# DLRM tower: sharing the one-hot construction between the Vector and Scalar engines, and reordering the last tile's transposes, pair products and MLP layers

A Trainium2 kernel in raw Bass, reviewed for correctness before it was run.

## The reference

~~~python
import numpy as np
import jax
import jax.numpy as jnp
def _softmax(x, axis=-1):
    return jax.nn.softmax(x, axis=axis)
def _gelu(x):
    return jax.nn.gelu(x, approximate=True)
def _silu(x):
    return jax.nn.silu(x)
def _sigmoid(x):
    return jax.nn.sigmoid(x)
def _layernorm(x, axis=-1, eps=1e-05):
    m = jnp.mean(x, axis=axis, keepdims=True)
    v = jnp.var(x, axis=axis, keepdims=True)
    return (x - m) / jnp.sqrt(v + eps)
def _scatter_add(tgt, idx, src, axis=0):
    return tgt.at[idx].add(src)
def _segment_sum(src, seg, n):
    return jax.ops.segment_sum(src, seg, n)
kernel_name = 'mk_dlrm_tower_d1_rec_r8_7775a5'
def setup_inputs(seed: int=0):
    np.random.seed(seed)
    _w = jnp.asarray
    def _rec_inputs():
        import jax
        import jax.numpy as jnp
        _tk = jax.random.key(seed)
        ids = jnp.stack([jax.random.randint(jax.random.fold_in(_tk, 200 + f), (512,), 0, v, jnp.int32) for f, v in enumerate([125000, 12500, 12500, 12500, 1250, 1250, 1250, 1250, 1000, 12500, 1000, 1000, 1000, 1250, 12500, 1250, 1000, 1250, 1250, 12500, 12500, 12500, 1000, 1000, 1000, 1000])], axis=1)
        tbl_0 = 0.05 * jax.random.normal(jax.random.fold_in(_tk, 500 + 0), (125000, 128), jnp.float32)
        tbl_1 = 0.05 * jax.random.normal(jax.random.fold_in(_tk, 500 + 1), (12500, 128), jnp.float32)
        tbl_2 = 0.05 * jax.random.normal(jax.random.fold_in(_tk, 500 + 2), (12500, 128), jnp.float32)
        tbl_3 = 0.05 * jax.random.normal(jax.random.fold_in(_tk, 500 + 3), (12500, 128), jnp.float32)
        tbl_4 = 0.05 * jax.random.normal(jax.random.fold_in(_tk, 500 + 4), (1250, 128), jnp.float32)
        tbl_5 = 0.05 * jax.random.normal(jax.random.fold_in(_tk, 500 + 5), (1250, 128), jnp.float32)
        tbl_6 = 0.05 * jax.random.normal(jax.random.fold_in(_tk, 500 + 6), (1250, 128), jnp.float32)
        tbl_7 = 0.05 * jax.random.normal(jax.random.fold_in(_tk, 500 + 7), (1250, 128), jnp.float32)
        tbl_8 = 0.05 * jax.random.normal(jax.random.fold_in(_tk, 500 + 8), (1000, 128), jnp.float32)
        tbl_9 = 0.05 * jax.random.normal(jax.random.fold_in(_tk, 500 + 9), (12500, 128), jnp.float32)
        tbl_10 = 0.05 * jax.random.normal(jax.random.fold_in(_tk, 500 + 10), (1000, 128), jnp.float32)
        tbl_11 = 0.05 * jax.random.normal(jax.random.fold_in(_tk, 500 + 11), (1000, 128), jnp.float32)
        tbl_12 = 0.05 * jax.random.normal(jax.random.fold_in(_tk, 500 + 12), (1000, 128), jnp.float32)
        tbl_13 = 0.05 * jax.random.normal(jax.random.fold_in(_tk, 500 + 13), (1250, 128), jnp.float32)
        tbl_14 = 0.05 * jax.random.normal(jax.random.fold_in(_tk, 500 + 14), (12500, 128), jnp.float32)
        tbl_15 = 0.05 * jax.random.normal(jax.random.fold_in(_tk, 500 + 15), (1250, 128), jnp.float32)
        tbl_16 = 0.05 * jax.random.normal(jax.random.fold_in(_tk, 500 + 16), (1000, 128), jnp.float32)
        tbl_17 = 0.05 * jax.random.normal(jax.random.fold_in(_tk, 500 + 17), (1250, 128), jnp.float32)
        tbl_18 = 0.05 * jax.random.normal(jax.random.fold_in(_tk, 500 + 18), (1250, 128), jnp.float32)
        tbl_19 = 0.05 * jax.random.normal(jax.random.fold_in(_tk, 500 + 19), (12500, 128), jnp.float32)
        tbl_20 = 0.05 * jax.random.normal(jax.random.fold_in(_tk, 500 + 20), (12500, 128), jnp.float32)
        tbl_21 = 0.05 * jax.random.normal(jax.random.fold_in(_tk, 500 + 21), (12500, 128), jnp.float32)
        tbl_22 = 0.05 * jax.random.normal(jax.random.fold_in(_tk, 500 + 22), (1000, 128), jnp.float32)
        tbl_23 = 0.05 * jax.random.normal(jax.random.fold_in(_tk, 500 + 23), (1000, 128), jnp.float32)
        tbl_24 = 0.05 * jax.random.normal(jax.random.fold_in(_tk, 500 + 24), (1000, 128), jnp.float32)
        tbl_25 = 0.05 * jax.random.normal(jax.random.fold_in(_tk, 500 + 25), (1000, 128), jnp.float32)
        _rk = jax.random.fold_in(_tk, 7)
        r_dense_features = -0.000520686 + 1.00062 * jax.random.normal(jax.random.fold_in(_rk, 101), (512, 128), jnp.float32)
        W_top1 = 0.0405887 * jax.random.normal(jax.random.fold_in(_tk, 801), (607, 512), jnp.float32)
        W_top2 = 0.0441942 * jax.random.normal(jax.random.fold_in(_tk, 802), (512, 256), jnp.float32)
        W_top3 = 0.0625 * jax.random.normal(jax.random.fold_in(_tk, 803), (256, 1), jnp.float32)
        b_top1 = jnp.zeros((512,), jnp.float32)
        b_top2 = jnp.zeros((256,), jnp.float32)
        return (r_dense_features, ids, tbl_0, tbl_1, tbl_2, tbl_3, tbl_4, tbl_5, tbl_6, tbl_7, tbl_8, tbl_9, tbl_10, tbl_11, tbl_12, tbl_13, tbl_14, tbl_15, tbl_16, tbl_17, tbl_18, tbl_19, tbl_20, tbl_21, tbl_22, tbl_23, tbl_24, tbl_25, W_top1, b_top1, W_top2, b_top2, W_top3)
    r_dense_features, ids, tbl_0, tbl_1, tbl_2, tbl_3, tbl_4, tbl_5, tbl_6, tbl_7, tbl_8, tbl_9, tbl_10, tbl_11, tbl_12, tbl_13, tbl_14, tbl_15, tbl_16, tbl_17, tbl_18, tbl_19, tbl_20, tbl_21, tbl_22, tbl_23, tbl_24, tbl_25, W_top1, b_top1, W_top2, b_top2, W_top3 = _rec_inputs()
    def _L0_rec_setup():
        import jax, jax.numpy as jnp
        import numpy as np
        F = 26
        key = jax.random.key(seed)
        k1, k2 = jax.random.split(key)
        B, D = (2048, 128)
        dense_features = jax.random.normal(k1, (B, D), dtype=jnp.float32)
        sparse_features = jax.random.normal(k2, (B, F, D), dtype=jnp.float32)
        return {'dense_features': dense_features, 'sparse_features': sparse_features}
    _L0_rec_all = _L0_rec_setup()
    _L0_rec_in = {k: v for k, v in _L0_rec_all.items() if k in ()}
    del _L0_rec_all
    return {'r_dense_features': r_dense_features, 'ids': ids, 'tbl_0': tbl_0, 'tbl_1': tbl_1, 'tbl_2': tbl_2, 'tbl_3': tbl_3, 'tbl_4': tbl_4, 'tbl_5': tbl_5, 'tbl_6': tbl_6, 'tbl_7': tbl_7, 'tbl_8': tbl_8, 'tbl_9': tbl_9, 'tbl_10': tbl_10, 'tbl_11': tbl_11, 'tbl_12': tbl_12, 'tbl_13': tbl_13, 'tbl_14': tbl_14, 'tbl_15': tbl_15, 'tbl_16': tbl_16, 'tbl_17': tbl_17, 'tbl_18': tbl_18, 'tbl_19': tbl_19, 'tbl_20': tbl_20, 'tbl_21': tbl_21, 'tbl_22': tbl_22, 'tbl_23': tbl_23, 'tbl_24': tbl_24, 'tbl_25': tbl_25, 'W_top1': W_top1, 'b_top1': b_top1, 'W_top2': W_top2, 'b_top2': b_top2, 'W_top3': W_top3}
def reference(r_dense_features, ids, tbl_0, tbl_1, tbl_2, tbl_3, tbl_4, tbl_5, tbl_6, tbl_7, tbl_8, tbl_9, tbl_10, tbl_11, tbl_12, tbl_13, tbl_14, tbl_15, tbl_16, tbl_17, tbl_18, tbl_19, tbl_20, tbl_21, tbl_22, tbl_23, tbl_24, tbl_25, W_top1, b_top1, W_top2, b_top2, W_top3):
    import jax
    import jax.numpy as jnp
    def _L0_rec_ref(dense_features, sparse_features):
        import jax, jax.numpy as jnp
        import numpy as np
        F = 26
        B, D = dense_features.shape
        combined = jnp.concatenate((dense_features[:, None, :], sparse_features), axis=1)
        interactions = jnp.einsum('bfd,bgd->bfg', combined, combined)
        iu, ju = jnp.triu_indices(F + 1, k=1)
        interactions_flat = interactions[:, iu, ju]
        return jnp.concatenate((dense_features, interactions_flat), axis=1)
    e = jnp.stack([tbl_0[ids[:, 0]], tbl_1[ids[:, 1]], tbl_2[ids[:, 2]], tbl_3[ids[:, 3]], tbl_4[ids[:, 4]], tbl_5[ids[:, 5]], tbl_6[ids[:, 6]], tbl_7[ids[:, 7]], tbl_8[ids[:, 8]], tbl_9[ids[:, 9]], tbl_10[ids[:, 10]], tbl_11[ids[:, 11]], tbl_12[ids[:, 12]], tbl_13[ids[:, 13]], tbl_14[ids[:, 14]], tbl_15[ids[:, 15]], tbl_16[ids[:, 16]], tbl_17[ids[:, 17]], tbl_18[ids[:, 18]], tbl_19[ids[:, 19]], tbl_20[ids[:, 20]], tbl_21[ids[:, 21]], tbl_22[ids[:, 22]], tbl_23[ids[:, 23]], tbl_24[ids[:, 24]], tbl_25[ids[:, 25]]], axis=1)
    z = _L0_rec_ref(r_dense_features, e)
    z = z.reshape(z.shape[0], -1)
    h = jnp.concatenate([z, r_dense_features], axis=1)
    h = jnp.maximum(h @ W_top1 + b_top1, 0.0)
    h = jnp.maximum(h @ W_top2 + b_top2, 0.0)
    y = h @ W_top3
    return y
_drawn_inputs = setup_inputs
def setup_inputs(seed=0):
    import zlib
    import numpy as np
    out = dict(_drawn_inputs(seed))
    spreads = {'b_top1': (0.0, 0.1), 'b_top2': (0.0, 0.1)}
    factors = {}
    for name, (base, spread) in spreads.items():
        noise = np.random.default_rng([zlib.crc32(name.encode()), seed]).standard_normal(out[name].shape)
        drawn = base * np.exp(spread * noise) if base else spread * noise
        out[name] = jnp.asarray(drawn.astype(out[name].dtype))
    for name, factor in factors.items():
        out[name] = (out[name] * factor).astype(out[name].dtype)
    return out
~~~

## The kernel before

This version passed the check below.

~~~python
import concourse.bass as bass
from concourse import mybir
from contextlib import ExitStack
BATCH = 512
DIM = 128
TABLES = 26
FEATS = TABLES + 1
ROWS = 128
TILES = BATCH // ROWS
HID1, HID2 = 512, 256
PAIRS = FEATS * (FEATS - 1) // 2
TABLE_BUFS = 3
PICKED = [8, 10, 11, 12, 16, 22, 23]
PICKS = len(PICKED)
PICK_VOCAB = 1000
PICK_CHUNKS = 8
PICK_PARTS = PICK_VOCAB // PICK_CHUNKS
PIECES = 2
GATHERED = [i for i in range(TABLES) if i not in PICKED]
FIXED = 1 + PICKS
SLOTS = [0] + [i + 1 for i in PICKED] + [i + 1 for i in GATHERED]
RING = 4
GROUP_SIZES = [4, 3, 3, 3, 2, 2, 1, 1]
GROUPS = [range(sum(GROUP_SIZES[:g]), sum(GROUP_SIZES[:g + 1])) for g in range(len(GROUP_SIZES))]
BUNCH = 16
BUNCHES = ROWS // BUNCH
USES = len(GROUPS) + BUNCHES
assert sum(GROUP_SIZES) == len(GATHERED) and USES % RING == 0 and len(GROUPS) % RING == 0
WD_AT = 2
EARLY, LATE = range(0, 4), range(4, 8)
GROUPS_AFTER_PICK = [(), (0,), (1,), (2,), (3,4), (5,), (6, 7)]
SPAN = (FEATS - 1) // 2
ROUND_CHUNKS = 3
ROUND_COLS = FEATS // ROUND_CHUNKS
ROUND_ROWS = ROUND_COLS * SPAN
PITCH = FEATS + SPAN
assert FEATS % 2 and ROUND_CHUNKS * ROUND_COLS == FEATS
STAGE_PARTS = [(0, SPAN + 1, 0, SPAN, 0), (SPAN + 1, FEATS, 1, FEATS - 1, SPAN + 1), (0, SPAN, SPAN + 1, FEATS, FEATS)]
QUADS, QUAD = 4, 32
PAIR_ROWS = FEATS - 1
QUAD_CHUNKS = -(-PAIR_ROWS // QUADS)
H1_TILES = HID1 // 128
H2_TILES = HID2 // 128
def dlrm_tower(nc, dense_t, ids, ids_picked, tables, w_dense, w_round, w_quad, b1, w2, b2, w3, pairs_dram, out):
    fp32 = mybir.dt.float32
    fp32r = mybir.dt.float32r
    i32 = mybir.dt.int32
    ALU = mybir.AluOpType
    ACT = mybir.ActivationFunctionType
    ctx = ExitStack()
    with ctx:
        def sb(name, shape, dt=fp32):
            return ctx.enter_context(nc.sbuf_tensor(name, shape, dt))
        def bank(name):
            return ctx.enter_context(nc.psum_tensor(name, [128, 512], fp32))
        def sem(name):
            return ctx.enter_context(nc.semaphore(name))
        idx = sb("idx", [ROWS, TILES, TABLES], i32)
        emb = sb("emb", [ROWS, 2, len(GATHERED), DIM])
        fixedT = sb("fixedT", [DIM, FIXED, BATCH])
        embT = sb("embT", [DIM, ROWS, FEATS])
        pick_ids = sb("pick_ids", [PICK_PARTS, PICKS, BATCH], i32)
        vocab = sb("vocab", [PICK_PARTS, PICK_CHUNKS])
        one_hot = [sb(f"one_hot{b}", [PICK_PARTS, PICK_CHUNKS, BATCH], fp32r) for b in range(2)]
        table = sb("table", [PICK_PARTS, TABLE_BUFS, PICK_CHUNKS * DIM])
        high = [sb(f"high{b}", [PICK_PARTS, PICK_CHUNKS * DIM], fp32r) for b in range(2)]
        low = [sb(f"low{b}", [PICK_PARTS, PICK_CHUNKS * DIM], fp32r) for b in range(2)]
        stage = sb("stage", [FEATS, FEATS, ROWS])
        z_round = sb("z_round", [ROUND_ROWS, TILES - 1, ROUND_CHUNKS, ROWS])
        z_quad = sb("z_quad", [128, QUAD_CHUNKS, ROWS])
        h1 = sb("h1", [128, H1_TILES, ROWS])
        h2 = sb("h2", [128, H2_TILES, ROWS])
        y = sb("y", [1, BATCH])
        wd_in2 = sb("wd_in2", [DIM, 2, HID1])
        wd_sb = sb("wd_sb", [DIM, HID1])
        w_round_sb = sb("w_round_sb", [ROUND_ROWS, ROUND_CHUNKS, HID1])
        w_quad_sb = sb("w_quad_sb", [128, QUAD_CHUNKS, HID1])
        w2_sb = sb("w2_sb", [128, H1_TILES, HID2])
        w3_sb = sb("w3_sb", [128, H2_TILES])
        b1_sb = sb("b1_sb", [128, H1_TILES])
        b2_sb = sb("b2_sb", [128, H2_TILES])
        ident = sb("ident", [128, 128])
        ring = [bank(f"ring{b}") for b in range(RING)]
        ps_h1 = [bank(f"ps_h1{b}") for b in range(2)]
        ps_h2 = [bank(f"ps_h2{m}") for m in range(H2_TILES)]
        ps_y = ps_h2[0][0:1, ROWS:2 * ROWS]
        ps_pick = ps_h2
        idx0_in = sem("idx0_in")
        idx_in = sem("idx_in")
        dense_in = sem("dense_in")
        pick_ids_in = [sem(f"pick_ids_in{i}") for i in range(PICKS)]
        table_in = [sem(f"table_in{i}") for i in range(PICKS)]
        gathered = [[sem(f"gathered{b}_{g}") for g in range(len(GROUPS))] for b in range(2)]
        wd_in = sem("wd_in")
        w_round_in = sem("w_round_in")
        w_quad_in = sem("w_quad_in")
        w2_in = sem("w2_in")
        b1_in = sem("b1_in")
        b2_in = sem("b2_in")
        w3_in = sem("w3_in")
        ident_clear = sem("ident_clear")
        ident_ready = sem("ident_ready")
        vocab_ready = sem("vocab_ready")
        z_clear = sem("z_clear")
        wd_ready = sem("wd_ready")
        high_ready = sem("high_ready")
        low_ready = sem("low_ready")
        one_hot_ready = sem("one_hot_ready")
        picked = sem("picked")
        pick_out = sem("pick_out")
        pairs_out = sem("pairs_out")
        pairs_in = sem("pairs_in")
        fixed_placed = sem("fixed_placed")
        first_placed = sem("first_placed")
        filled = sem("filled")
        emptied = [sem(f"emptied{b}") for b in range(RING)]
        h1_sum = sem("h1_sum")
        h1_ready = [sem(f"h1_ready{b}") for b in range(2)]
        h2_sum = sem("h2_sum")
        h2_ready = [sem(f"h2_ready{k}") for k in range(H2_TILES)]
        y_sum = sem("y_sum")
        y_ready = sem("y_ready")
        out_done = sem("out_done")
        block = ctx.enter_context(nc.Block())
        def group_use(t, g):
            return t * USES + g
        def bunch_use(t, i):
            return t * USES + len(GROUPS) + i
        def copy_group(eng, copy, t, g):
            eng.wait_ge(filled, group_use(t, g) + 1)
            k = len(GROUPS[g])
            src = ring[g % RING][:, 0:k * ROWS].rearrange("p (f s) -> p s f", f=k)
            first = FIXED + GROUPS[g][0]
            copy(embT[:, :, first:first + k], src).then_inc(emptied[g % RING], 1)
        def stage_bunch(eng, copy, t, i):
            eng.wait_ge(filled, bunch_use(t, i) + 1)
            src = ring[i % RING][0:FEATS, 0:BUNCH * FEATS].rearrange("p (s g) -> p g s", g=FEATS)
            copy(stage[:, :, i * BUNCH:(i + 1) * BUNCH], src).then_inc(emptied[i % RING], 1)
        def place_bunch(eng, copy, i):
            eng.wait_ge(filled, bunch_use(TILES - 1, i) + 1)
            src = ring[i % RING][0:PAIR_ROWS, 0:BUNCH * FEATS].rearrange("p (s g) -> p g s", g=FEATS)
            for j in range(QUADS):
                cols = src[:, 1 + j::QUADS, :]
                last = copy(z_quad[QUAD * j:QUAD * j + PAIR_ROWS, 0:cols.shape[1], i * BUNCH:(i + 1) * BUNCH], cols)
            last.then_inc(emptied[i % RING], 1)
        @block.sync
        def _(sp):
            ids_v = ids.rearrange("(t p) f -> p t f", p=ROWS)
            sp.dma_start(idx[:, 0, :], ids_v[:, 0, :]).then_inc(idx0_in, 16)
            sp.dma_start(fixedT[:, 0, :], dense_t).then_inc(dense_in, 16)
            for i in range(1, PICKS):
                if i >= 2:
                    sp.wait_ge(high_ready, i - 1)
                if i >= TABLE_BUFS:
                    sp.wait_ge(low_ready, i - TABLE_BUFS + 1)
                if i == WD_AT:
                    sp.dma_start(idx[:, 1:TILES, :], ids_v[:, 1:TILES, :]).then_inc(idx_in, 16)
                    sp.dma_start(wd_in2[:, :, :], w_dense).then_inc(wd_in, 16)
                sp.dma_start(pick_ids[:, i, :], ids_picked[i:i + 1, :].to_broadcast([PICK_PARTS, BATCH])
                             ).then_inc(pick_ids_in[i], 16)
                sp.dma_start(table[:, i % TABLE_BUFS, :], tables[PICKED[i]].rearrange("(p c) d -> p (c d)", c=PICK_CHUNKS)
                             ).then_inc(table_in[i], 16)
            sp.wait_ge(high_ready, PICKS - 1)
            sp.dma_start(b1_sb[:, :], b1).then_inc(b1_in, 16)
            sp.dma_start(b2_sb[:, :], b2).then_inc(b2_in, 16)
            sp.dma_start(w3_sb[:, :], w3).then_inc(w3_in, 16)
            sp.dma_start(w_round_sb[:, :, :], w_round).then_inc(w_round_in, 16)
            sp.dma_start(w2_sb[:, :, :], w2.rearrange("(k p) n -> p k n", p=128)).then_inc(w2_in, 16)
            def turn_pairs(t):
                for b in range(RING):
                    sp.wait_ge(emptied[b], (t + 1) * (USES // RING))
                for f, f_end, g, g_end, row in STAGE_PARTS:
                    to = pairs_dram[t, 0:FEATS * PITCH, :].rearrange("(g f) s -> f g s", f=PITCH)
                    sp.dma_start(to[row:row + f_end - f, g:g_end, :], stage[f:f_end, g:g_end, :]).then_inc(pairs_out, 16)
                sp.wait_ge(pairs_out, (t + 1) * (16 * len(STAGE_PARTS)))
                turned = pairs_dram[t, :, :].rearrange("(g r) s -> g r s", r=PITCH + 1)
                if t:
                    sp.wait_ge(pairs_in, t * (16 * ROUND_CHUNKS))
                for c in range(ROUND_CHUNKS):
                    sp.dma_start(z_round[:, t, c, :], turned[c * ROUND_COLS:(c + 1) * ROUND_COLS, 1:SPAN + 1, :]
                                 ).then_inc(pairs_in, 16)
            turn_pairs(0)
            sp.dma_start(w_quad_sb[:, :, :], w_quad).then_inc(w_quad_in, 16)
            for t in range(1, TILES - 1):
                turn_pairs(t)
            sp.wait_ge(y_ready, TILES)
            sp.dma_start(out.rearrange("b o -> o b"), y[:, :]).then_inc(out_done, 16)
            sp.wait_ge(out_done, 16)
        @block.gpsimd
        def _(pool):
            nc.gpsimd.memset(ident[:, :], 0.0).then_inc(ident_clear, 1)
            nc.gpsimd.iota(vocab[:, :], [[1, PICK_CHUNKS]], base=0, channel_multiplier=PICK_CHUNKS,
                           allow_small_or_imprecise_dtypes=True).then_inc(vocab_ready, 1)
            pool.wait_ge(ident_clear, 1)
            nc.gpsimd.affine_select(out=ident[:, :], in_=ident[:, :], compare_op=ALU.not_equal, fill=1.0,
                                    base=0, pattern=[[-1, 128]], channel_multiplier=1).then_inc(ident_ready, 1)
            nc.gpsimd.memset(z_quad[:, :, :], 0.0).then_inc(z_clear, 1)
            pool.wait_ge(idx0_in, 16)
            for t in range(TILES):
                if t == 1:
                    pool.wait_ge(idx_in, 16)
                for g, feats in enumerate(GROUPS):
                    if t >= 2:
                        pool.wait_ge(filled, group_use(t - 2, g) + 1)
                    for k in feats:
                        i = GATHERED[k]
                        pool.indirect_dma_start(emb[:, t % 2, k, :], None, tables[i],
                                                bass.IndirectOffsetOnAxis(idx[:, t, i:i + 1], 0)
                                                ).then_inc(gathered[t % 2][g], 16)
        @block.tensor
        def _(pe):
            def transpose_group(t, g):
                pe.wait_ge(gathered[t % 2][g], (t // 2 + 1) * (16 * len(GROUPS[g])))
                if t or g >= RING:
                    pe.wait_ge(emptied[g % RING], t * (USES // RING) + g // RING)
                for n, k in enumerate(GROUPS[g]):
                    last = nc.tensor.transpose(ring[g % RING][:, n * ROWS:(n + 1) * ROWS], emb[:, t % 2, k, :], ident[:, :])
                last.then_inc(filled, 1)
            def pick_table(i):
                pe.wait_ge(high_ready, i + 1)
                if i >= 2:
                    pe.wait_ge(pick_out, i - 1)
                for n, part in enumerate((high[i % 2], low[i % 2])):
                    if n:
                        pe.wait_ge(low_ready, i + 1)
                    for c in range(PICK_CHUNKS):
                        if n == 0:
                            pe.wait_ge(one_hot_ready, i * PICK_CHUNKS + c + 1)
                        last = nc.tensor.matmul(ps_pick[i % 2][:, :], part[:, c * DIM:(c + 1) * DIM],
                                                one_hot[i % 2][:, c, :], start=(c == 0 and n == 0),
                                                stop=(c == PICK_CHUNKS - 1 and n == 1))
                last.then_inc(picked, 1)
            def pair_products(t):
                pe.wait_ge(fixed_placed, t + 1)
                pe.wait_ge(first_placed, 1)
                for b in range(RING):
                    pe.wait_ge(emptied[b], bunch_use(t, b) // RING if isinstance(t, int)
                               else t * (USES // RING) + len(GROUPS) // RING)
                for i in range(BUNCHES):
                    if i >= RING:
                        pe.wait_ge(emptied[i % RING], t * (USES // RING) + (len(GROUPS) + i) // RING)
                    for n in range(BUNCH):
                        s = i * BUNCH + n
                        last = nc.tensor.matmul(ring[i % RING][0:FEATS, n * FEATS:(n + 1) * FEATS],
                                                embT[:, s, :], embT[:, s, :], start=True, stop=True)
                    last.then_inc(filled, 1)
            def h1_out(n):
                return ps_h1[n // 2][:, (n % 2) * ROWS:(n % 2 + 1) * ROWS]
            def layer1(t):
                pe.wait_ge(wd_ready, 1)
                pe.wait_ge(w_round_in, 16)
                for n in range(H1_TILES):
                    nc.tensor.matmul(h1_out(n), wd_sb[:, n * 128:(n + 1) * 128], fixedT[:, 0, bass.ds(t * ROWS, ROWS)],
                                     start=(n % 2 == 0), stop=False, skip_group_check=True)
                    if n == 0:
                        pe.wait_ge(pairs_in, (t + 1) * (16 * ROUND_CHUNKS))
                    for c in range(ROUND_CHUNKS):
                        last = nc.tensor.matmul(h1_out(n), w_round_sb[:, c, n * 128:(n + 1) * 128],
                                                z_round[:, t, c, :], start=False,
                                                stop=(c == ROUND_CHUNKS - 1), skip_group_check=True)
                    if n % 2:
                        last.then_inc(h1_sum, 1)
            def last_layer1_dense():
                for n in range(H1_TILES):
                    nc.tensor.matmul(h1_out(n), wd_sb[:, n * 128:(n + 1) * 128], fixedT[:, 0, (TILES - 1) * ROWS:],
                                     start=(n % 2 == 0), stop=False, skip_group_check=True)
            def last_layer1_pairs():
                pe.wait_ge(w_quad_in, 16)
                for b in range(RING):
                    pe.wait_ge(emptied[b], TILES * (USES // RING))
                for n in range(H1_TILES):
                    for q in range(QUAD_CHUNKS):
                        last = nc.tensor.matmul(h1_out(n), w_quad_sb[:, q, n * 128:(n + 1) * 128], z_quad[:, q, :],
                                                start=False, stop=(q == QUAD_CHUNKS - 1), skip_group_check=True)
                    if n % 2:
                        last.then_inc(h1_sum, 1)
            def layer2(t):
                pe.wait_ge(w2_in, 16)
                for b in range(2):
                    pe.wait_ge(h1_ready[b], t + 1)
                    for m in range(H2_TILES):
                        for k in (2 * b, 2 * b + 1):
                            last = nc.tensor.matmul(ps_h2[m][:, 0:ROWS], w2_sb[:, k, m * 128:(m + 1) * 128],
                                                    h1[:, k, :], start=(k == 0), stop=(k == H1_TILES - 1))
                        if b:
                            last.then_inc(h2_sum, 1)
            def layer3(t):
                pe.wait_ge(w3_in, 16)
                for k in range(H2_TILES):
                    pe.wait_ge(h2_ready[k], t + 1)
                    last = nc.tensor.matmul(ps_y, w3_sb[:, k:k + 1], h2[:, k, :],
                                            start=(k == 0), stop=(k == H2_TILES - 1))
                last.then_inc(y_sum, 1)
            pe.wait_ge(ident_ready, 1)
            for i in range(PICKS):
                pick_table(i)
                for g in GROUPS_AFTER_PICK[i]:
                    transpose_group(0, g)
            pair_products(0)
            for g in EARLY:
                transpose_group(1, g)
            for t in range(1, TILES - 1):
                for g in LATE:
                    transpose_group(t, g)
                pair_products(t)
                for g in EARLY[:1]:
                    transpose_group(t + 1, g)
                layer1(t - 1)
                for g in EARLY[1:2]:
                    transpose_group(t + 1, g)
                layer2(t - 1)
                for g in EARLY[2:]:
                    transpose_group(t + 1, g)
                layer3(t - 1)
            t = TILES - 1
            layer1(t - 1)
            transpose_group(t, LATE[0])
            layer2(t - 1)
            transpose_group(t, LATE[1])
            layer3(t - 1)
            last_layer1_dense()
            transpose_group(t, LATE[2])
            transpose_group(t, LATE[3])
            pair_products(t)
            last_layer1_pairs()
            layer2(t)
            layer3(t)
        @block.vector
        def _(dve):
            dve.wait_ge(vocab_ready, 1)
            for i in range(PICKS):
                if i == WD_AT + 1:
                    dve.wait_ge(wd_in, 16)
                    nc.vector.tensor_tensor(wd_sb[:, :], wd_in2[:, 0, :], wd_in2[:, 1, :],
                                            ALU.add).then_inc(wd_ready, 1)
                dve.wait_ge(pick_ids_in[i], 16)
                if i >= 2:
                    dve.wait_ge(picked, i - 1)
                for c in range(PICK_CHUNKS):
                    nc.vector.tensor_scalar(one_hot[i % 2][:, c, :], pick_ids[:, i, :], vocab[:, c:c + 1], None,
                                            ALU.is_equal).then_inc(one_hot_ready, 1)
                dve.wait_ge(high_ready, i + 1)
                nc.vector.tensor_tensor(low[i % 2][:, :], table[:, i % TABLE_BUFS, :], high[i % 2][:, :].bitcast(fp32),
                                        ALU.subtract).then_inc(low_ready, 1)
            dve.wait_ge(b1_in, 16)
            dve.wait_ge(b2_in, 16)
            def activate_h1(t):
                dve.wait_ge(h1_sum, t * 2 + 1)
                for n in (0, 1):
                    last = nc.vector.tensor_scalar(h1[:, n, :], ps_h1[0][:, n * ROWS:(n + 1) * ROWS],
                                                   b1_sb[:, n:n + 1], 0.0, ALU.add, ALU.max)
                last.then_inc(h1_ready[0], 1)
            def activate_h2(t):
                dve.wait_ge(h2_sum, t * H2_TILES + 1)
                nc.vector.tensor_scalar(h2[:, 0, :], ps_h2[0][:, 0:ROWS], b2_sb[:, 0:1], 0.0,
                                        ALU.add, ALU.max).then_inc(h2_ready[0], 1)
            def keep_y(t):
                dve.wait_ge(y_sum, t + 1)
                to = y[:, bass.ds(t * ROWS, ROWS)]
                nc.vector.tensor_copy(to, ps_y).then_inc(y_ready, 1)
            def stage_bunches(t):
                for i in range(0, BUNCHES, 2):
                    stage_bunch(dve, nc.vector.tensor_copy, t, i)
            def group(t, g):
                copy_group(dve, nc.vector.tensor_copy, t, g)
            stage_bunches(0)
            for g in EARLY[0::2]:
                group(1, g)
            for t in range(1, TILES - 1):
                for g in LATE[0::2]:
                    group(t, g)
                dve.wait_ge(pairs_out, t * (16 * len(STAGE_PARTS)))
                stage_bunches(t)
                group(t + 1, EARLY[0])
                activate_h1(t - 1)
                activate_h2(t - 1)
                group(t + 1, EARLY[2])
                keep_y(t - 1)
            t = TILES - 1
            activate_h1(t - 1)
            group(t, LATE[0])
            activate_h2(t - 1)
            keep_y(t - 1)
            group(t, LATE[2])
            dve.wait_ge(z_clear, 1)
            for i in range(0, BUNCHES, 2):
                place_bunch(dve, nc.vector.tensor_copy, i)
            activate_h1(t)
            activate_h2(t)
            keep_y(t)
        @block.scalar
        def _(act):
            act.dma_start(pick_ids[:, 0, :], ids_picked[0:1, :].to_broadcast([PICK_PARTS, BATCH])
                          ).then_inc(pick_ids_in[0], 16)
            act.dma_start(table[:, 0, :], tables[PICKED[0]].rearrange("(p c) d -> p (c d)", c=PICK_CHUNKS)
                          ).then_inc(table_in[0], 16)
            def copy_pick(i):
                act.wait_ge(picked, i + 1)
                nc.scalar.copy(fixedT[:, 1 + i, :], ps_pick[i % 2][:, :]).then_inc(pick_out, 1)
            for i in range(PICKS):
                act.wait_ge(table_in[i], 16)
                if i >= 2:
                    act.wait_ge(picked, i - 1)
                nc.scalar.copy(high[i % 2][:, :], table[:, i % TABLE_BUFS, :]).then_inc(high_ready, 1)
                if i >= 1:
                    copy_pick(i - 1)
                    for g in GROUPS_AFTER_PICK[i - 1]:
                        copy_group(act, nc.scalar.copy, 0, g)
            act.wait_ge(pick_out, PICKS - 1)
            act.wait_ge(dense_in, 16)
            nc.scalar.copy(embT[:, :, 0:PICKS], fixedT[:, 0:PICKS, 0:ROWS].rearrange("p f s -> p s f")
                           ).then_inc(first_placed, 1)
            act.wait_ge(picked, PICKS)
            nc.scalar.copy(embT[:, :, PICKS], ps_pick[(PICKS - 1) % 2][:, 0:ROWS]).then_inc(fixed_placed, 1)
            for g in GROUPS_AFTER_PICK[PICKS - 1]:
                copy_group(act, nc.scalar.copy, 0, g)
            copy_pick(PICKS - 1)
            act.wait_ge(pick_out, PICKS)
            act.wait_ge(b1_in, 16)
            act.wait_ge(b2_in, 16)
            def activate_h1(t):
                act.wait_ge(h1_sum, t * 2 + 2)
                for n in (2, 3):
                    last = nc.scalar.activation(h1[:, n, :], ps_h1[1][:, (n - 2) * ROWS:(n - 1) * ROWS],
                                                ACT.Relu, bias=b1_sb[:, n:n + 1])
                last.then_inc(h1_ready[1], 1)
            def activate_h2(t):
                act.wait_ge(h2_sum, t * H2_TILES + 2)
                nc.scalar.activation(h2[:, 1, :], ps_h2[1][:, 0:ROWS], ACT.Relu,
                                     bias=b2_sb[:, 1:2]).then_inc(h2_ready[1], 1)
            def stage_bunches(t):
                for i in range(1, BUNCHES, 2):
                    stage_bunch(act, nc.scalar.copy, t, i)
            def group(t, g):
                copy_group(act, nc.scalar.copy, t, g)
            def place_fixed(t):
                act.wait_ge(filled, group_use(t, 0) + 1)
                nc.scalar.copy(embT[:, :, 0:FIXED],
                               fixedT[:, :, bass.ds(t * ROWS, ROWS)].rearrange("p f s -> p s f")
                               ).then_inc(fixed_placed, 1)
            stage_bunches(0)
            place_fixed(1)
            for g in EARLY[1::2]:
                group(1, g)
            for t in range(1, TILES - 1):
                for g in LATE[1::2]:
                    group(t, g)
                act.wait_ge(pairs_out, t * (16 * len(STAGE_PARTS)))
                stage_bunches(t)
                place_fixed(t + 1)
                activate_h1(t - 1)
                group(t + 1, EARLY[1])
                activate_h2(t - 1)
                group(t + 1, EARLY[3])
            t = TILES - 1
            activate_h1(t - 1)
            group(t, LATE[1])
            activate_h2(t - 1)
            group(t, LATE[3])
            act.wait_ge(z_clear, 1)
            for i in range(1, BUNCHES, 2):
                place_bunch(act, nc.scalar.copy, i)
            activate_h1(t)
            activate_h2(t)
def lay_out(inputs):
    import numpy as np
    arrays = {"dense_t": np.asarray(inputs["r_dense_features"]).T, "ids": inputs["ids"]}
    arrays["ids_picked"] = np.asarray(inputs["ids"])[:, PICKED].T
    for i in range(TABLES):
        arrays[f"tbl_{i}"] = inputs[f"tbl_{i}"]
    w1 = np.asarray(inputs["W_top1"])
    arrays["w_dense"] = np.stack([w1[:DIM], w1[DIM + PAIRS:]], axis=1)
    w_round = np.zeros((ROUND_ROWS, ROUND_CHUNKS, HID1), w1.dtype)
    w_quad = np.zeros((128, QUAD_CHUNKS, HID1), w1.dtype)
    row = DIM
    for a in range(FEATS):
        for b in range(a + 1, FEATS):
            f, g = sorted((SLOTS.index(a), SLOTS.index(b)))
            q, j = divmod(g - 1, QUADS)
            w_quad[QUAD * j + f, q] = w1[row]
            d = g - f
            if d > SPAN:
                f, d = g, FEATS - d
            w_round[f % ROUND_COLS * SPAN + d - 1, f // ROUND_COLS] = w1[row]
            row += 1
    arrays["w_round"] = w_round
    arrays["w_quad"] = w_quad
    arrays["b1"] = np.asarray(inputs["b_top1"]).reshape(H1_TILES, 128).T
    arrays["w2"] = inputs["W_top2"]
    arrays["b2"] = np.asarray(inputs["b_top2"]).reshape(H2_TILES, 128).T
    arrays["w3"] = np.asarray(inputs["W_top3"]).reshape(H2_TILES, 128).T
    return {name: np.ascontiguousarray(a) for name, a in arrays.items()}
def kernel(**inputs):
    import concourse.bacc as _bacc
    from concourse import mybir as _mybir
    from concourse.bass_utils import run_bass_kernel_spmd as _run
    nc = _bacc.Bacc("TRN2", target_bir_lowering=False, num_devices=1)
    arrays = lay_out(inputs)
    ap = {name: nc.dram_tensor(f"in_{name}", a.shape, _mybir.dt.from_np(a.dtype), kind="ExternalInput").ap()
          for name, a in arrays.items()}
    out = nc.dram_tensor("out_y", (BATCH, 1), _mybir.dt.float32, kind="ExternalOutput").ap()
    pairs_dram = nc.dram_tensor("pairs_dram", (TILES - 1, FEATS * (PITCH + 1), ROWS), _mybir.dt.float32,
                                kind="Internal").ap()
    dlrm_tower(nc, ap["dense_t"], ap["ids"], ap["ids_picked"], [ap[f"tbl_{i}"] for i in range(TABLES)],
               ap["w_dense"], ap["w_round"], ap["w_quad"], ap["b1"], ap["w2"], ap["b2"], ap["w3"], pairs_dram, out)
    r = _run(nc, [{f"in_{name}": a for name, a in arrays.items()}], core_ids=[0])
    return r.results[0]["out_y"]
~~~

## The change

The change takes load off the Vector engine while the picked tables are looked up. The last of the eight one-hot chunks is now built on the Scalar engine as Relu(1 − (id − row)²), using a negated row index from a second iota and a small `distance` buffer. The sum of the two dense weight blocks moves out of the pick loop to just after it. For the last tile, all four late transposes run together and the pair products are issued before layer 3 of the previous tile, so the tensor engine waits less on copies.

~~~diff
--- before.py
+++ after.py
@@ -14,8 +14,9 @@
 PICKS = len(PICKED)
 PICK_VOCAB = 1000
 PICK_CHUNKS = 8
 PICK_PARTS = PICK_VOCAB // PICK_CHUNKS
+DVE_CHUNKS = PICK_CHUNKS - 1
 PIECES = 2
 GATHERED = [i for i in range(TABLES) if i not in PICKED]
 FIXED = 1 + PICKS
 SLOTS = [0] + [i + 1 for i in PICKED] + [i + 1 for i in GATHERED]
@@ -60,8 +61,10 @@
         fixedT = sb("fixedT", [DIM, FIXED, BATCH])
         embT = sb("embT", [DIM, ROWS, FEATS])
         pick_ids = sb("pick_ids", [PICK_PARTS, PICKS, BATCH], i32)
         vocab = sb("vocab", [PICK_PARTS, PICK_CHUNKS])
+        vocab_last = sb("vocab_last", [PICK_PARTS, 1])
+        distance = sb("distance", [PICK_PARTS, BATCH])
         one_hot = [sb(f"one_hot{b}", [PICK_PARTS, PICK_CHUNKS, BATCH], fp32r) for b in range(2)]
         table = sb("table", [PICK_PARTS, TABLE_BUFS, PICK_CHUNKS * DIM])
         high = [sb(f"high{b}", [PICK_PARTS, PICK_CHUNKS * DIM], fp32r) for b in range(2)]
         low = [sb(f"low{b}", [PICK_PARTS, PICK_CHUNKS * DIM], fp32r) for b in range(2)]
@@ -101,8 +104,10 @@
         ident_clear = sem("ident_clear")
         ident_ready = sem("ident_ready")
         vocab_ready = sem("vocab_ready")
         z_clear = sem("z_clear")
+        distance_ready = sem("distance_ready")
+        act_hot_ready = sem("act_hot_ready")
         wd_ready = sem("wd_ready")
         high_ready = sem("high_ready")
         low_ready = sem("low_ready")
         one_hot_ready = sem("one_hot_ready")
@@ -190,8 +195,10 @@
         def _(pool):
             nc.gpsimd.memset(ident[:, :], 0.0).then_inc(ident_clear, 1)
             nc.gpsimd.iota(vocab[:, :], [[1, PICK_CHUNKS]], base=0, channel_multiplier=PICK_CHUNKS,
                            allow_small_or_imprecise_dtypes=True).then_inc(vocab_ready, 1)
+            nc.gpsimd.iota(vocab_last[:, :], [[0, 1]], base=1 - PICK_CHUNKS, channel_multiplier=-PICK_CHUNKS,
+                           allow_small_or_imprecise_dtypes=True).then_inc(vocab_ready, 1)
             pool.wait_ge(ident_clear, 1)
             nc.gpsimd.affine_select(out=ident[:, :], in_=ident[:, :], compare_op=ALU.not_equal, fill=1.0,
                                     base=0, pattern=[[-1, 128]], channel_multiplier=1).then_inc(ident_ready, 1)
             nc.gpsimd.memset(z_quad[:, :, :], 0.0).then_inc(z_clear, 1)
@@ -224,9 +231,12 @@
                     if n:
                         pe.wait_ge(low_ready, i + 1)
                     for c in range(PICK_CHUNKS):
                         if n == 0:
-                            pe.wait_ge(one_hot_ready, i * PICK_CHUNKS + c + 1)
+                            if c < DVE_CHUNKS:
+                                pe.wait_ge(one_hot_ready, i * DVE_CHUNKS + c + 1)
+                            else:
+                                pe.wait_ge(act_hot_ready, i + 1)
                         last = nc.tensor.matmul(ps_pick[i % 2][:, :], part[:, c * DIM:(c + 1) * DIM],
                                                 one_hot[i % 2][:, c, :], start=(c == 0 and n == 0),
                                                 stop=(c == PICK_CHUNKS - 1 and n == 1))
                 last.then_inc(picked, 1)
@@ -313,36 +323,32 @@
                     transpose_group(t + 1, g)
                 layer3(t - 1)
             t = TILES - 1
             layer1(t - 1)
-            transpose_group(t, LATE[0])
+            for g in LATE:
+                transpose_group(t, g)
             layer2(t - 1)
-            transpose_group(t, LATE[1])
+            pair_products(t)
             layer3(t - 1)
             last_layer1_dense()
-            transpose_group(t, LATE[2])
-            transpose_group(t, LATE[3])
-            pair_products(t)
             last_layer1_pairs()
             layer2(t)
             layer3(t)
         @block.vector
         def _(dve):
             dve.wait_ge(vocab_ready, 1)
             for i in range(PICKS):
-                if i == WD_AT + 1:
-                    dve.wait_ge(wd_in, 16)
-                    nc.vector.tensor_tensor(wd_sb[:, :], wd_in2[:, 0, :], wd_in2[:, 1, :],
-                                            ALU.add).then_inc(wd_ready, 1)
                 dve.wait_ge(pick_ids_in[i], 16)
                 if i >= 2:
                     dve.wait_ge(picked, i - 1)
-                for c in range(PICK_CHUNKS):
+                for c in range(DVE_CHUNKS):
                     nc.vector.tensor_scalar(one_hot[i % 2][:, c, :], pick_ids[:, i, :], vocab[:, c:c + 1], None,
                                             ALU.is_equal).then_inc(one_hot_ready, 1)
                 dve.wait_ge(high_ready, i + 1)
                 nc.vector.tensor_tensor(low[i % 2][:, :], table[:, i % TABLE_BUFS, :], high[i % 2][:, :].bitcast(fp32),
                                         ALU.subtract).then_inc(low_ready, 1)
+            dve.wait_ge(wd_in, 16)
+            nc.vector.tensor_tensor(wd_sb[:, :], wd_in2[:, 0, :], wd_in2[:, 1, :], ALU.add).then_inc(wd_ready, 1)
             dve.wait_ge(b1_in, 16)
             dve.wait_ge(b2_in, 16)
             def activate_h1(t):
                 dve.wait_ge(h1_sum, t * 2 + 1)
@@ -378,14 +384,14 @@
                 keep_y(t - 1)
             t = TILES - 1
             activate_h1(t - 1)
             group(t, LATE[0])
+            group(t, LATE[2])
             activate_h2(t - 1)
-            keep_y(t - 1)
-            group(t, LATE[2])
             dve.wait_ge(z_clear, 1)
             for i in range(0, BUNCHES, 2):
                 place_bunch(dve, nc.vector.tensor_copy, i)
+            keep_y(t - 1)
             activate_h1(t)
             activate_h2(t)
             keep_y(t)
         @block.scalar
@@ -401,8 +407,17 @@
                 act.wait_ge(table_in[i], 16)
                 if i >= 2:
                     act.wait_ge(picked, i - 1)
                 nc.scalar.copy(high[i % 2][:, :], table[:, i % TABLE_BUFS, :]).then_inc(high_ready, 1)
+                act.wait_ge(pick_ids_in[i], 16)
+                act.wait_ge(vocab_ready, 2)
+                if i:
+                    act.wait_ge(act_hot_ready, i)
+                nc.scalar.activation(distance[:, :], pick_ids[:, i, :], ACT.Square,
+                                     bias=vocab_last[:, :]).then_inc(distance_ready, 1)
+                act.wait_ge(distance_ready, i + 1)
+                nc.scalar.activation(one_hot[i % 2][:, DVE_CHUNKS, :], distance[:, :], ACT.Relu, bias=1.0,
+                                     scale=-1.0).then_inc(act_hot_ready, 1)
                 if i >= 1:
                     copy_pick(i - 1)
                     for g in GROUPS_AFTER_PICK[i - 1]:
                         copy_group(act, nc.scalar.copy, 0, g)
@@ -454,10 +469,10 @@
                 group(t + 1, EARLY[3])
             t = TILES - 1
             activate_h1(t - 1)
             group(t, LATE[1])
+            group(t, LATE[3])
             activate_h2(t - 1)
-            group(t, LATE[3])
             act.wait_ge(z_clear, 1)
             for i in range(1, BUNCHES, 2):
                 place_bunch(act, nc.scalar.copy, i)
             activate_h1(t)
~~~

## The check

The check is the build for the chip, then a run in the instruction-level simulator with its race detector on. The run must end, and the outputs must be finite and agree with the reference within bounds. The ways it can end:

A. it passes
B. a data race: two accesses to the same memory (SBUF, PSUM or DRAM) that nothing orders, a PSUM bank conflict among them
C. a semaphore race: a wait that different increments can meet, or an increment or clear that is not ordered with a wait and can change what the wait sees
D. deadlock or hang: instructions wait on each other for ever, whether the build finds the cycle, the simulator stops, or the run times out
E. NaN or inf turns up in an output or on the way
F. wrong values: finite, but they differ from the reference by more than the check allows
G. a read of memory that was never written or still holds another tile's data, or an access out of bounds
H. the build refuses the kernel: no space, an operand or instruction that the hardware rules do not allow, or a check of the builder such as low-precision accumulation
I. the chip stops the program with an error

## The review, before the run

**New one-hot chunk, values.** `vocab_last` has base 1 − 8 = −7 and multiplier −8, so partition p holds −(8p + 7). That is the negative of `vocab[p, 7]`, and it matches the `(p c) d` table layout. Ids are below 1000, so the square stays below 10⁶ and is exact in fp32. Relu(1 − d²) gives 1 at d = 0 and 0 at any other integer. The output tile is fp32r, as `high` already is when the Scalar engine writes it.

**`distance`, one buffer for seven picks.** Square increments `distance_ready`, and `act.wait_ge(distance_ready, i + 1)` precedes the Relu that reads it. The next Square is behind `act.wait_ge(act_hot_ready, i)`. Both directions are closed.

**`one_hot[i % 2]`.** The Vector engine writes chunks 0–6 and the Scalar engine writes chunk 7, so the regions are disjoint. PE waits `i * DVE_CHUNKS + c + 1`, against seven increments per pick, and `act_hot_ready` at `i + 1` for chunk 7. Rewriting at i + 2 is behind `picked` on both engines; on the Scalar engine that wait precedes the `high` copy in the same trip.

**`vocab_ready`.** Two Pool iotas now increment it. The Vector engine waits for 1 and needs only the first iota; the Scalar engine waits for 2. Both increments come from one engine in program order, as with `one_hot_ready` and `filled`. If completions on Pool were treated as unordered, the wait for 1 would be ambiguous. This place deserves the least trust in synchronisation.

**Pick-loop deadlock.** Trip i of the Scalar engine needs `pick_ids_in[i]`, `vocab_ready` 2 and `picked` i − 1. It produces `high` and chunk 7 of pick i before it waits for pick i − 1 in `copy_pick`. SP's load i waits only for `high` of pick i − 2 and `low` of pick i − 3. No cycle.

**`wd_sb`.** Its sum now follows the loop. Its readers are `layer1`, behind `pe.wait_ge(wd_ready, 1)`, and `last_layer1_dense`, later on PE. The load does not depend on the sum.

**Last tile, ring.** `filled` still counts groups 4–7 and then bunches 0–7, so `group_use` and `bunch_use` hold. Transposes wait for `emptied` 13, met by groups 0–3 in the loop. `pair_products(3)` waits for 14, then 15 for bunches 4–7; the pair layer waits for 16. Vector copies groups 4 and 6 and Scalar copies 5 and 7 before `activate_h2(2)`, so PE gets 14 without needing anything later.

**Last tile, `ps_h2[0]` and `ps_y`.** `layer3(2)` writes this bank only after `h2_ready[0]` reaches 3, when the Vector read is over. `keep_y(2)` now follows the placements. The next writer is `layer2(3)`, behind `h1_ready[0]` ≥ 4, which Vector raises after `keep_y(2)`. The placements need only `filled` and `z_clear`, so the delayed `keep_y` blocks nothing.

**`ps_h1`, `h1`, `h2`.** `last_layer1_dense` follows `layer2(2)`, which waited for both `h1_ready`. No other group opens in those banks before the pair matmuls accumulate. `h1` and `h2` are rewritten only after sums that PE issues behind the old readers. `y_ready` still reaches 4.

**Space.** The buffers sum to about 182 KiB per partition with the new 2 KiB; the Trainium skill's SBUF page gives about 208 KiB usable. About 70 semaphores are used.

**Builder.** The new forms include an int32 input to an activation, a float `bias=1.0` and an iota pattern of `[[0, 1]]`. The skill's ScalarE page allows immediate or per-partition bias and scale. Square, Relu and Copy are cheap functions, so table sets do not threaten the values.

Chances: A 87%, B 3%, C 3%, D 2%, E 0.5%, F 1.5%, G 0.5%, H 2%, I 0.5%.

Forecast: A.

## The result

The version passed the check.

## An earlier try

An earlier version of this change failed with a data race:

~~~text
RaceCondition: Single-core race (core 0)
WRITE(distance) without proper synchronization with prior op READ(distance) which is Activation instruction #5, but this WRITE is only synchronized with Activation instructions through #4.
Prior Instruction I-1605 : ACT Activation wait:S[distance_ready]>=1 out=[dt.float32r@one_hot0_set+3584:[[4096, 125], [1, 512]]] in=[dt.float32@distance_set:[[512, 125], [1, 512]], 1, -1, 0] func=ActivationFunctionType.Relu  update:S[act_hot_ready]++1
Current Instruction I-1610 : ACT Activation wait:S[vocab_ready]>=2 out=[dt.float32@distance_set:[[512, 125], [1, 512]]] in=[dt.int32@pick_ids_set+512:[[3584, 125], [1, 512]], dt.float32@vocab_last_set:[[1, 125], [1, 1]], 1, 0] func=ActivationFunctionType.Square  update:S[distance_ready]++1
~~~

From that version to this one:

~~~diff
--- before.py
+++ after.py
@@ -410,6 +410,8 @@
                 nc.scalar.copy(high[i % 2][:, :], table[:, i % TABLE_BUFS, :]).then_inc(high_ready, 1)
                 act.wait_ge(pick_ids_in[i], 16)
                 act.wait_ge(vocab_ready, 2)
+                if i:
+                    act.wait_ge(act_hot_ready, i)
                 nc.scalar.activation(distance[:, :], pick_ids[:, i, :], ACT.Square,
                                      bias=vocab_last[:, :]).then_inc(distance_ready, 1)
                 act.wait_ge(distance_ready, i + 1)
~~~

## Which parts matter

Each of these was run through the same check:

- the change without its part at lines 228 to 324 (from `pe.wait_ge(one_hot_ready, i * PICK_CHUNKS + c + 1)`) of the kernel before: failed with a data race ("RaceCondition: Single-core race (core 0) / READ(one_hot0) without proper synchronization with prior op WRITE(one_hot0) which is Activation instruction #5, but this READ is only synchronized with Activation instructions through #3. / Prior Instruction I-1605 : ACT Activation wait:S[distance_ready]>=1 out=[dt.float32r@one_hot0_set+3584:[[4096, 125], [1, 512]]] in=[dt.float32@distance_set:[[512, 125], [1, 512]], 1, -1, 0] func=ActivationFunctionType.Relu  update:S[act_hot_ready]++1")
- the change without its part at lines 388 to 459 (from `activate_h1(t)`) of the kernel before: deadlocked ("DeadlockException: Deadlock detected! / simulate(): machine quiescent with 32 timeline(s) still parked — deadlock: /   core 0 I-1439: parked on SemWait { wait: SyncWait { sync_type: semaphore, id: 150, ant_name: Some("picked"), wait_mode: sem_ge_imm, wait_value: Some(1), wait_reg: None }, receive_overhead_ns: 7 }")

## Why

The version passed, and every count below agrees with the code. The runs decide three points: the `distance` reuse, PE's separate wait for chunk 7, and the presence of its producer. The last-tile reorder is checked only by the passing run and by counting.

**`distance`, reused seven times on one engine.** Relu of trip i reads the buffer that Square of trip i + 1 overwrites. Both run on the Scalar engine, and program order alone does not satisfy the race detector.

The earlier try lacked `act.wait_ge(act_hot_ready, i)` and failed. Its prior op waits `S[distance_ready]>=1` and writes `one_hot0_set+3584`, which is 7 × 512, so it is Relu of trip 0. Its current op reads `pick_ids_set+512`, which is pick 1, so it is Square of trip 1. The engine was known complete only "through #4". Counting two DMAs, the `high` copy, Square and Relu, #4 is Square and #5 is Relu. The added wait covers #5. The opposite direction, Square before Relu, is ordered by `act.wait_ge(distance_ready, i + 1)`.

**PE's read of chunk 7.** Vector now adds seven to `one_hot_ready` per pick, so PE waits `i * DVE_CHUNKS + c + 1` for chunks 0 to 6 and `pe.wait_ge(act_hot_ready, i + 1)` for chunk 7. One left-out run kept the old wait. For pick 0 and chunk 7 that wait asks for 8, which Vector reaches with its first chunk of pick 1. The wait passes although Relu need not have finished, and the detector reported READ(one_hot0) against the Relu that writes `one_hot0_set+3584`. That part also held PE's last-tile reorder, about which this failure says nothing.

**The producer of chunk 7.** The other left-out run removed the Scalar one-hot code, together with the moved `keep_y(t - 1)` on Vector and the moved `group(t, LATE[3])` on the Scalar engine. In pick 0, PE reaches its `act_hot_ready` wait before `last.then_inc(picked, 1)`. Nothing increments that semaphore, so `picked` stays at 0. The Scalar engine in trip 1 (`copy_pick(0)`) and Vector in trip 2 both wait for `picked` ≥ 1. The message names that wait but not the engine. It comes before the last tile, so the two moved lines are untested by it.

**Chunk 7 values.** `vocab_last` is −(8p + 7), the negative of `vocab[p, 7]`. For integer ids below 1000, Relu(1 − d²) is 1 at d = 0 and 0 elsewhere. A base of `PICK_CHUNKS - 1` without the sign would give wrong values (not run).

**Last-tile ring.** Transposes of groups 4 to 7 need `emptied` 13. `pair_products(3)` needs 14 on each bank, then 15 for bunches 4 to 7. The pair layer needs 16.

Vector copies groups 4 and 6, and Scalar copies 5 and 7, before anything that needs `pair_products(3)` or later PE work. With Vector's old order, `group(t, LATE[2])` would stand behind `keep_y(t - 1)`, which waits for `layer3(2)`. PE issues `layer3(2)` after `pair_products(3)`, which needs that very copy, so the engines would deadlock (not run).

**`ps_y` in `ps_h2[0]`.** `layer3(2)` writes after `h2_ready[0]` reaches 3, when Vector's read of that bank is over. `layer2(3)`, the next writer, waits for `h1_ready[0]` = 4, which Vector raises after `keep_y(2)`.

**`vocab_ready`.** Vector waits for 1 and Scalar for 2. The detector accepted both, so the two Pool increments caused no complaint.

**Not settled.** No run isolates the `wd_sb` move or the last-tile reorder on its own.

## On a chip

The Trainium skill's ScalarE page says that activations are evaluated from tables and gives Square an error budget of 1 ULP; if Square(1) came out one step below 1 on a chip, a neighbouring id would get a weight near 6e-8 instead of 0, which should be harmless. Whether the simulator evaluates those tables is not shown. No chip run or timing is shown, so the gain from moving work to the Scalar engine is also open.

## The review in hindsight

The forecast was right, and the deciding step was to check `distance` in both directions: the review named `act.wait_ge(act_hot_ready, i)` as the guard for the next Square. The earlier try shows that exactly this line separates a race from a pass. The review also matched PE's new waits to seven increments per pick, and it worked out 13, 14, 15 and 16 for the last tile.

It gave least trust to `vocab_ready`, with two Pool increments and a wait for 1. That caution was reasonable, but the check accepted it.

One small point: it grouped Square with Relu and Copy as "cheap functions, so table sets do not threaten the values". The ScalarE page lists Square under the 1 ULP budget, but its list of functions present in every set names relu, copy, identity and abs. What normally protects the values, by that page, is that the compiler back end places a load before each activation that needs one. The conclusion did not depend on the difference.

## What to carry to other kernels

When a scratch buffer is reused in a loop by two instructions of one engine, look for a semaphore wait in both directions: write before read, and last read before the next write. Program order on one engine was not enough for the race detector here.

When part of a counted production moves to another engine, recompute every wait on the old semaphore. A stale threshold can be met by increments of the next trip and pass without covering the data, so it may show as a race before it shows as a hang.
